# A change to a kernel

A Trainium2 kernel in raw Bass. Each change is traced through the code before it is run; then its result is given, and at the end why.

## The inputs

The reference program's inputs, by name, type and shape:

~~~text
x: float32 [2, 2048, 512]
ctx_1024: float32 [2, 154, 512]
itok_BxS2_4_31999: int32 [2, 154]
ctxb_2048x64: float32 [2, 154, 64]
mask_BxS2_ik0: int32 [2, 154]
L0_xattn_A: float32 [64, 64]
L0_xattn_Bmat: float32 [512, 64]
L0_xattn_Cmat: float32 [64, 512]
L0_xattn_W_in: float32 [512, 512]
L0_xattn_b_in: float32 [512]
L0_xattn_W_qkv: float32 [1536, 512]
L0_xattn_b_qkv: float32 [1536]
L0_xattn_W_o: float32 [512, 512]
L0_xattn_b_o: float32 [512]
L0_xattn_W_prog: float32 [512, 64]
L0_xattn_b_prog: float32 [512]
L0_xattn_g1: float32 [512]
L0_xattn_beta1: float32 [512]
L0_xattn_g2: float32 [512]
L0_xattn_beta2: float32 [512]
L1_xattn_Wq: float32 [512, 1024]
L1_xattn_bq: float32 [1024]
L1_xattn_Wk: float32 [512, 1024]
L1_xattn_bk: float32 [1024]
L1_xattn_Wv: float32 [512, 1024]
L1_xattn_bv: float32 [1024]
L1_xattn_Wo: float32 [1024, 512]
L1_xattn_bo: float32 [512]
L1_xattn_gamma: float32 [512]
L1_xattn_beta: float32 [512]
~~~

## The kernel

This version passes the check below. Parts that the changes do not touch are left out, as marked.

~~~python
from collections import Counter
from contextlib import ExitStack
import concourse.bass as bass
from concourse import mybir
F32 = mybir.dt.float32
F32R = mybir.dt.float32r
I32 = mybir.dt.int32
ALU = mybir.AluOpType
ACT = mybir.ActivationFunctionType
AX_X = mybir.AxisListType.X
P = 128
D = 512
KC = D // P
BATCH, SEQ = 2, 2048
TOKENS = BATCH * SEQ
BLOCK = 512
TILES = BLOCK // P
NBLK = TOKENS // BLOCK
BLK_PER_BATCH = SEQ // BLOCK
SLOTS = 2 * TILES
KEYS = 154
MAIN = P
REM = KEYS - MAIN
GAP = 32
CW = 2 * MAIN + 2 * GAP
HD = 64
PAIRW = 2 * KEYS
SECOND = MAIN + GAP
PW = SECOND + KEYS
STATE = 64
EPS = 1e-5
SCALE = 1.0 / 8.0
MASKED = 3.0e38
NO_KEY = 2.0e38
CHUNK = 16
CHUNKS = SEQ // CHUNK
ROUNDS = 2
SETTLED = 2.0 ** -18
def load_row(row):
    return row.rearrange("(a n) -> a n", a=1).broadcast_to([P, row.shape[0]])
PREV, CUR, NEXT = -1, 0, 1
TURN, AHEAD, VALUES, LOW_X, LOW_CAT, FILL, DRAIN, REFILL, STORE = range(9)
TAIL = (
    dict(ON=(0, DRAIN), OT=(1, REFILL), OL=(2, LOW_CAT), WO=(3, FILL), RD=(4, TURN), RN=(6, DRAIN), ST=(6, STORE),
         YT=(7, REFILL), YL=(8, LOW_CAT), U=(9, FILL)),
    dict(ON=(0, DRAIN), OT=(1, REFILL), OL=(2, LOW_CAT), WO=(3, FILL), RD=(4, LOW_X), RN=(5, DRAIN), ST=(7, STORE)),
)
HEAD = (
    dict(LD=((0, STORE), (0, STORE), (2, STORE), (6, STORE)),
         LN=((0, STORE), (1, STORE), (5, STORE), (8, STORE)),
         BI=((2, STORE), (4, STORE), (7, STORE), (10, STORE)),
         XT=((1, FILL), (3, FILL), (6, FILL), (9, FILL)),
         XL=((2, LOW_X), (4, LOW_X), (8, LOW_X), (10, LOW_X)),
         Q=((10, FILL), (12, FILL), (13, FILL), (16, FILL))),
    dict(LD=((0, STORE), (0, STORE), (0, STORE), (7, STORE)),
         HS=((0, TURN), (1, TURN), (2, TURN), (4, TURN)),
         SS=((4, FILL), (7, FILL), (8, FILL), (10, FILL)),
         XT=((5, FILL), (7, FILL), (8, FILL), (12, FILL)),
         BI=((5, DRAIN), (7, DRAIN), (9, DRAIN), (12, DRAIN)),
         XL=((6, LOW_X), (8, LOW_X), (9, LOW_X), (13, LOW_X)),
         Q=((13, FILL), (17, FILL), (22, FILL), (25, FILL), (29, FILL), (32, FILL), (34, FILL), (36, FILL))),
)
OF_TILE = ("RD", "RN", "ST")
def places(layer):
    pairs = KC if layer == 0 else 2 * KC
    steps = TILES * pairs
    put = [(g - 2, AHEAD, "S", g) for g in range(steps)] + [(g, TURN, "PT", g) for g in range(steps)]
    put += [(g + 1, VALUES, "PV", g) for g in range(steps)]
    for o in range(steps // KC):
        for kind, (step, phase) in TAIL[layer].items():
            if kind not in OF_TILE or layer == 0:
                put.append((KC * (o + 1) + step, phase, kind, o))
            elif o % 2:
                put.append((KC * (o + 1) + step, phase, kind, o // 2))
    for kind, at in HEAD[layer].items():
        put += [(step - steps, phase, kind, j) for j, (step, phase) in enumerate(at)]
    return steps, put
class Plan:
    def __init__(self, steps, put):
        self.steps, self.put = steps, sorted(put, key=lambda x: (x[0], x[1]))
    def start(self):
        early = [(kind, NEXT, idx) for step, _, kind, idx in self.put if step < 0]
        return sorted(early, key=lambda x: ("LD", "HS", "LN").index(x[0]) if x[0] in ("LD", "HS", "LN") else 3)
    def items(self, first=False, last=False):
        at = []
        for rel in (PREV, CUR, NEXT):
            if (rel == PREV and first) or (rel == NEXT and last):
                continue
            for step, phase, kind, idx in self.put:
                here = step + rel * self.steps
                if 0 <= here < self.steps:
                    at.append((here, phase, kind, rel, idx))
        return [(kind, rel, idx) for _, _, kind, rel, idx in sorted(at, key=lambda x: (x[0], x[1]))]
    def end(self):
        return [(kind, CUR, idx) for step, _, kind, idx in self.put if step >= self.steps]
ALSO = {"SS": ("T", "drained"), "XT": ("T",), "OT": ("T",), "YT": ("T",),
        "XL": ("split", "drained"), "OL": ("split", "drained"), "YL": ("split", "drained"),
        "Q": ("G",), "U": ("G", "cat_read"), "WO": ("cat_read",)}
def counted(items, par):
    n = Counter()
    for kind, rel, idx in items:
        n[kind] += 1
        n.update(ALSO.get(kind, ()))
        if kind in ("LD", "ST"):
            n[kind, TILES * ((par + rel) % 2) + idx] += 1
    return n
class Item:
    def __init__(self, kind, blk, par, idx, seen, per=None, trip=0):
        self.kind, self.blk, self.par, self.idx = kind, blk, par, idx
        self.seen, self.per, self.trip = Counter(seen), per or {}, trip
    def done(self, x):
        return self.seen[x] + (self.per[x] * self.trip if self.per.get(x) else 0)
    def side(self, x):
        assert self.per.get(x, 0) % 2 == 0
        return self.seen[x] % 2
    @property
    def batch(self):
        return self.blk // BLK_PER_BATCH
    @property
    def tile(self):
        return self.blk * TILES + self.idx
    @property
    def slot(self):
        return TILES * self.par + self.idx
def walk(eng, plan):
    base = Counter()
    def straight(some, n, par):
        for kind, rel, idx in some:
            yield Item(kind, n + rel, (par + rel) % 2, idx, base)
            base.update(counted([(kind, rel, idx)], par))
    yield from straight(plan.start(), -1, 1)
    yield from straight(plan.items(first=True), 0, 0)
    body = plan.items()
    trips = (NBLK - 2) // 2
    per = counted(body, 1) + counted(body, 0)
    with eng.Fori(0, trips, 1) as i:
        seen = Counter(base)
        for half in range(2):
            n, par = 2 * i + (1 + half), (1 + half) % 2
            for kind, rel, idx in body:
                yield Item(kind, n + rel, (par + rel) % 2, idx, seen, per, i)
                seen.update(counted([(kind, rel, idx)], par))
    for x in per:
        base[x] += per[x] * trips
    yield from straight(plan.items(last=True), NBLK - 1, (NBLK - 1) % 2)
    yield from straight(plan.end(), NBLK - 1, (NBLK - 1) % 2)
def after(eng, sem, value):
    if isinstance(value, int) and value <= 0:
        return
    eng.wait_ge(sem, value)
class Chain:
    def __init__(self, eng, sem):
        self.eng, self.sem, self.n = eng, sem, 0
    def then(self, ins):
        self.n += 1
        ins.then_inc(self.sem, 1)
        self.eng.wait_ge(self.sem, self.n)
def product(nc, out, stationary, moving, start, stop):
    (sh, sl), (mh, ml) = stationary, moving
    nc.tensor.matmul(out, sh, mh, start=start, stop=False)
    nc.tensor.matmul(out, sh, ml, start=False, stop=False)
    return nc.tensor.matmul(out, sl, mh, start=False, stop=stop)
def build(nc, a, y_dram):
    scratch = nc.dram_tensor("x1_dram", (TOKENS, D), F32, kind="Internal").ap()
    with ExitStack() as ctx:
        sb, sem = makers(nc, ctx)
        keep = dict(
            ident=sb("ident", [P, P], F32),
            hu=sb("hu", [P, BATCH, 1 + SEQ], F32),
            aa=sb("aa", [P, STATE], F32),
            cc=sb("cc", [P, D], F32),
            room=sb("room", [P, 3, KC * 2 * D], F32),
            room_in=sem("room_in"),
            bank=[ctx.enter_context(nc.psum_tensor(f"bank{i}", [P, 512], F32)) for i in range(8)],
        )
        with ExitStack() as c0:
            sb0, _ = makers(nc, c0)
            l0 = attention_tensors(sb0, "0", KC)
            l0 |= dict(
                wu=[sb0(f"wu_{x}", [P, KC, P], F32R) for x in ("high", "low")],
                ubias=sb0("ubias", [P, 1], F32),
                mod=sb0("mod", [P, BATCH, D], F32),
            )
            with ExitStack() as cp:
                prepare_layer0(nc, cp, sem, a, keep, l0)
            with ExitStack() as cw:
                run_layer(nc, cw, sem, 0, keep, l0, a["x"], scratch,
                          [a[w].rearrange("(k p) n -> p k n", p=P) for w in ("Wk", "Wv", "Wo")])
        with ExitStack() as c1:
            sb1, _ = makers(nc, c1)
            l1 = attention_tensors(sb1, "1", 2 * KC)
            l1 |= dict(
                mask=sb1("mask", [P, BATCH, 2, KEYS], F32),
                gamma=sb1("gamma", [P, D], F32),
                beta=sb1("beta", [P, D], F32),
            )
            with ExitStack() as cs:
                scan_and_prepare_layer1(nc, cs, sem, a, keep, l1)
            with ExitStack() as cw:
                run_layer(nc, cw, sem, 1, keep, l1, scratch, y_dram)
def makers(nc, ctx):
    sb = lambda name, shape, dt: ctx.enter_context(nc.sbuf_tensor(name, shape, dt))
    sem = lambda name: ctx.enter_context(nc.semaphore(name))
    return sb, sem
def attention_tensors(sb, tag, pairs):
    width = pairs * P
    return dict(
        pairs=pairs,
        wq=[sb(f"wq{tag}_{x}", [P, KC, width], F32R) for x in ("high", "low")],
        wo=[sb(f"wo{tag}_{x}", [P, pairs, D], F32R) for x in ("high", "low")],
        nbq=sb(f"nbq{tag}", [P, pairs], F32),
        kbd=sb(f"kbd{tag}", [P, BATCH, pairs, PAIRW], F32),
        vm=sb(f"vm{tag}", [P, BATCH, width], F32),
        vr=sb(f"vr{tag}", [P, BATCH, pairs, P], F32),
        bo=sb(f"bo{tag}", [P, D], F32),
    )
def evacuate_keys(nc, bank, l, u, bias):
    for e, (main, rem) in enumerate(((0, MAIN), (KEYS + REM, KEYS))):
        rows = slice(HD * e, HD * e + HD)
        nc.scalar.activation(l["kbd"][rows, :, u, main:main + MAIN],
                             bank[rows, 0:2 * MAIN].rearrange("p (b k) -> p b k", b=BATCH),
                             ACT.Identity, bias=bias[rows])
        last = nc.scalar.activation(l["kbd"][rows, :, u, rem:rem + REM],
                                    bank[rows, 2 * MAIN:CW].rearrange("p (b k) -> p b k", b=BATCH)[:, :, 0:REM],
                                    ACT.Identity, bias=bias[rows])
    return last
def evacuate_values(nc, bank, l, group, col):
    if group < BATCH:
        return nc.scalar.activation(l["vm"][:, group, col:col + D], bank[:], ACT.Copy)
    first = col // P
    for b in range(BATCH):
        for e in range(2):
            src = bank[GAP * b:GAP * b + REM, :].rearrange("p (u e d) -> p u e d", e=2, d=HD)[:, :, e, :]
            last = nc.scalar.activation(l["vr"][GAP * e:GAP * e + REM, b, first:first + D // P,
                                                HD * e:HD * e + HD], src, ACT.Copy)
    return last
def context_columns(group):
    return slice(group * MAIN, group * MAIN + (MAIN if group < BATCH else 2 * GAP))
def context_transposes(nc, bank, src, group, ident):
    w = MAIN if group < BATCH else 2 * GAP
    for k in range(KC):
        last = nc.tensor.transpose(bank[:, w * k:w * k + w], src[0:w, group, P * k:P * k + P], ident[0:w, 0:w])
    return last
def split_weight(nc, dve, l_pair, src, done):
    high, low = l_pair
    nc.vector.tensor_copy(high, src).then_inc(done[0], 1)
    done[1] += 1
    dve.wait_ge(done[0], done[1])
    nc.vector.tensor_tensor(low, src, high.bitcast(F32), ALU.subtract).then_inc(done[0], 1)
    done[1] += 1
def prepare_layer0(nc, ctx, sem, a, keep, l0):
    sb, _ = makers(nc, ctx)
    bank, ident = keep["bank"], keep["ident"]
    NQKV = 3 * KC
    nat = keep["room"][:, 0:2, :].rearrange("p a (r n) -> p (a r) n", n=D)
    g1, b1 = sb("g1_row", [P, D], F32), sb("beta1_row", [P, D], F32)
    wt = sb("wt", [P, 4, KC, D], F32)
    product_out = sb("product_out", [P, D], F32)
    vbo = sb("values_bias_through_wo", [P, D], F32)
    wb = sb("wb", [P, NQKV], F32)
    bqkv = sb("bqkv_col", [P, NQKV], F32)
# ... lines 262 to 289 left out
    SMALL = 16 * 14
    block = ctx.enter_context(nc.Block())
    @block.sync
    def _(sp):
        sp.wait_ge(padded, 1)
        for b in range(BATCH):
            sp.dma_start(cx[:, b, :], a["ctx"][b, 0:MAIN, :]).then_inc(ctx_in, 16)
            sp.dma_start(cx[GAP * b:GAP * b + REM, 2, :], a["ctx"][b, MAIN:KEYS, :]).then_inc(ctx_in, 16)
        sp.dma_start(g1[:], load_row(a["g1"])).then_inc(row_in, 16)
        sp.dma_start(b1[:], load_row(a["beta1"])).then_inc(row_in, 16)
        wqkv = a["W_qkv"].rearrange("(m r p) n -> m p r n", p=P, r=KC)
        for m in (1, 2, 0):
            sp.dma_start(nat[:, KC * m:KC * m + KC, :], wqkv[m]).then_inc(w_in[m], 16)
        sp.dma_start(nat[:, NQKV:, :], a["W_o"].rearrange("(r p) n -> p r n", p=P)).then_inc(w_in[3], 16)
# ... lines 304 to 483 left out
def scan_and_prepare_layer1(nc, ctx, sem, a, keep, l1):
    sb, _ = makers(nc, ctx)
    bank, ident, hu, aa = keep["bank"], keep["ident"], keep["hu"], keep["aa"]
    U = l1["pairs"]
    W = U * P
# ... lines 489 to 507 left out
    SMALL = 16 * (4 + 7)
    SCAN_STEPS = ROUNDS * CHUNK
    JOB_BANKS = 5
    FIRST_JOB = 4
    def jobs_after(step):
        if step is None:
            return range((SCAN_STEPS - FIRST_JOB + 1) // 2, len(jobs))
        n, odd = divmod(step - FIRST_JOB, 2)
        return [n] if n >= 0 and not odd and n < len(jobs) else []
    before = hu[:, :, 0:SEQ].rearrange("p b (c s) -> p b c s", s=CHUNK)
# ... lines 518 to 536 left out
    def _(pool):
        nc.gpsimd.memset(cx[0:2 * GAP, 2, :], 0.0).then_inc(padded, 1)
        nc.gpsimd.memset(ones[:], 1.0).then_inc(consts, 1)
        nc.gpsimd.memset(l1["kbd"][:], 0.0).then_inc(zeroed, 1)
        nc.gpsimd.memset(l1["vr"][:], 0.0).then_inc(zeroed, 1)
    @block.tensor
    def _(pe):
        def scan_step(t, s):
            for b in range(BATCH):
                pe.wait_ge(h_ready, BATCH * s + b + 1)
                nc.tensor.matmul(bank[b][0:STATE, 0:CHUNKS], aa[:], before[:, b, :, bass.ds(t, 1)],
                                 start=True, stop=True).then_inc(z_ready, 1)
# ... lines 549 to 590 left out
        def scan_step(t, s):
            for b in range(BATCH):
                act.wait_ge(z_ready, BATCH * s + b + 1)
                nc.scalar.activation(state[0:STATE, b, :, bass.ds(t, 1)], bank[b][0:STATE, 0:CHUNKS].unsqueeze(2),
                                     ACT.Silu).then_inc(h_ready, 1)
# ... lines 596 to 657 left out
def run_layer(nc, ctx, sem, layer, keep, l, src_dram, dst_dram, next_weights=()):
    sb, _ = makers(nc, ctx)
    name = lambda x: f"{x}_l{layer}"
    U = l["pairs"]
# ... lines 662 to 686 left out
    S, PT, O, T, G, W = keep["bank"][0:2], keep["bank"][2], keep["bank"][3], keep["bank"][4:6], keep["bank"][6], keep["bank"][7]
# ... lines 688 to 704 left out
    def _(sp):
        for it in walk(sp, plan):
            if it.kind == "LD":
                if layer == 0:
                    after(sp, s["out_ready"], it.done("RN"))
                else:
                    after(sp, slot_out[it.slot], 16 * it.done(("ST", it.slot)))
                sp.dma_start(ring[:, it.slot, :], src_dram[rows(it), :]).then_inc(slot_in[it.slot], 16)
                if next_weights and isinstance(it.blk, int) and it.blk == 1 and it.idx < 3:
                    sp.dma_start(keep["room"][:, it.idx, :].rearrange("p (k n) -> p k n", n=next_weights[it.idx].shape[2]), next_weights[it.idx]).then_inc(keep["room_in"], 16)
            elif it.kind == "ST":
                sp.wait_ge(s["out_ready"], it.done("ST") + 1)
                if layer == 0:
                    sp.dma_start(dst_dram[rows(it), :], out[:, it.idx % 2, :]).then_inc(slot_out[it.idx % 2], 16)
# ... lines 719 to 723 left out
    def _(pe):
        def transposes(it, chunk):
            after(pe, s["T_drained"], it.done("T") - 1)
            for k in range(KC):
                last = nc.tensor.transpose(T[it.side("T")][:, P * k:P * k + P], chunk(k), ident[:])
            last.then_inc(s[it.kind + "_filled"], 1)
        for it in walk(pe, plan):
            if it.kind == "SS":
                pe.wait_ge(s["hs_ready"], it.done("SS") + 1)
                after(pe, s["T_drained"], it.done("T") - 1)
                nc.tensor.matmul(T[it.side("T")][:], hs[:, it.idx, :], cc[:], start=True, stop=True).then_inc(
                    s["SS_filled"], 1)
            elif it.kind == "XT":
                if layer == 0:
                    pe.wait_ge(s["tile_normed"], it.done("XT") + 1)
                    transposes(it, lambda k: xn[:, it.idx % 2, P * k:P * k + P])
                else:
# ... lines 741 to 765 left out
            elif it.kind == "PV":
# ... lines 767 to 769 left out
                if first:
                    after(pe, s["heads_ready"], it.done("ON"))
                nc.tensor.matmul(O[:, col:col + P], pt[:, side, 2 * P:3 * P],
                                 vr[:, bass.ds(it.batch * (U * P) + u * P, P)], start=first, stop=False)
# ... lines 774 to 777 left out
                last.then_inc(s["pv_done"], 1)
            elif it.kind == "OT":
                pe.wait_ge(s["heads_ready"], it.done("ON"))
                transposes(it, lambda k: heads[:, P * k:P * k + P])
            elif it.kind == "WO":
                part = it.idx % 2 if layer else 0
                pe.wait_ge(s["T_drained"], it.done("drained"))
                if part == 0:
                    tile = it.done("WO") if layer == 0 else it.blk * TILES + it.idx // 2
                    after(pe, s["W_drained"], tile)
                for k in range(KC):
                    last = product(nc, W[:], [x[:, k, :] for x in cat], [w[:, KC * part + k, :] for w in l["wo"]],
                                   start=(k == 0 and part == 0), stop=(k == KC - 1 and (part == 1 or layer == 0)))
                last.then_inc(s["cat_used"], 1)
            elif it.kind == "YT":
                pe.wait_ge(s["out_normed"], it.done("YT") + 1)
                transposes(it, lambda k: yn[:, P * k:P * k + P])
            elif it.kind == "U":
# ... lines 796 to 802 left out
    def _(act):
        bank_T = [t[:].rearrange("p (k c) -> p k c", k=KC) for t in T]
        act.wait_ge(s["pads"], 4)
        for it in walk(act, plan):
            if it.kind in ("XT", "OT", "YT"):
                act.wait_ge(s[it.kind + "_filled"], it.done(it.kind) + 1)
                if it.kind == "XT":
                    after(act, s["G_filled"], it.done("Q"))
                    dst = xt[0][:, :, P * it.idx:P * it.idx + P]
# ... lines 812 to 834 left out
    def _(dve):
        bank_T = [t[:].rearrange("p (k c) -> p k c", k=KC) for t in T]
        def statistics(which, x, step, count, ready):
            nc.vector.bn_stats(stats[:, which, :], x).then_inc(step, 1)
            dve.wait_ge(step, count + 1)
            dve.sem_inc(s["passed_dve"], 1)
            nc.vector.bn_aggr(mv[:, which, :], stats[:, which, :]).then_inc(ready, 1)
        for it in walk(dve, plan):
            if it.kind == "LN":
                dve.wait_ge(slot_in[it.slot], 16 * it.done(("LD", it.slot)))
                after(dve, s["tile_normed"], it.done("LN") - 1)
                statistics(it.idx % 2, ring[:, it.slot, :], s["tile_step"], it.done("LN"), s["tile_stats"])
            elif it.kind == "SS":
                dve.wait_ge(slot_in[it.slot], 16 * it.done(("LD", it.slot)))
                dve.wait_ge(s["SS_filled"], it.done("SS") + 1)
                nc.vector.tensor_tensor(ring[:, it.slot, :], T[it.side("T")][:], ring[:, it.slot, :], ALU.add).then_inc(s["T_drained"], 1)
            elif it.kind in ("XL", "OL", "YL"):
                dve.wait_ge(s["T_high"], it.done("split") + 1)
                high, low = ([x[:, :, P * it.idx:P * it.idx + P] for x in xt] if it.kind == "XL" else [x[:] for x in cat])
                nc.vector.tensor_tensor(low, bank_T[it.side("drained")], high.bitcast(F32), ALU.subtract).then_inc(s["T_drained"], 1)
            elif it.kind == "S":
# ... lines 856 to 873 left out
            elif it.kind == "PT":
                dve.wait_ge(s["pt_filled"], it.done("PT") + 1)
                after(dve, s["pv_done"], it.done("PT") - 1)
                nc.vector.tensor_copy(pt[:, it.idx % 2, :], PT[:, 0:3 * P]).then_inc(s["pt_drained"], 1)
            elif it.kind == "ON":
                dve.wait_ge(s["pv_done"], KC * (it.done("ON") + 1))
                nc.vector.reciprocal(inv[:], sums[:, it.idx % 2, :]).then_inc(s["inverses"], 1)
                dve.wait_ge(s["inverses"], it.done("ON") + 1)
                nc.vector.tensor_tensor(heads[:].rearrange("p (h d) -> p h d", d=HD), O[:].rearrange("p (h d) -> p h d", d=HD),
                                        inv[:].unsqueeze(2).to_broadcast([P, 2 * KC, HD]), ALU.mult).then_inc(s["heads_ready"], 1)
            elif it.kind == "RD":
                tile, x = it.done("RD"), ring[:, it.slot, :]
                dve.wait_ge(s["cat_used"], it.done("cat_read"))
                dve.wait_ge(s["bias_added"], tile + 1)
                nc.vector.tensor_tensor(x, W[:], x, ALU.add).then_inc(s["W_drained"], 1)
            elif it.kind == "RN":
                tile, x = it.done("RN"), ring[:, it.slot, :]
                dve.wait_ge(s["W_drained"], tile + 1)
                after(dve, s["out_normed"], tile)
                statistics(2, x, s["out_step"], tile, s["out_stats"])
    @block.gpsimd
    def _(pool):
# ... lines 896 to 899 left out
        def normalised(which, out, x, step, count, done):
# ... lines 901 to 908 left out
            if layer == 0:
                after(pool, *((s["YT_filled"], it.done("RN")) if which == 2 else (s["XT_filled"], it.done("LN") - 1)))
            pool.sem_inc(s["passed_pool"], 1)
            nc.gpsimd.tensor_scalar(out, x, rstd[:, which, 1:2], rstd[:, which, 0:1], ALU.mult, ALU.add).then_inc(done, 1)
        for it in walk(pool, plan):
# ... lines 914 to 921 left out
            elif it.kind == "HS":
                after(pool, s["SS_filled"], it.done("SS"))
                nc.gpsimd.tensor_copy(hs[:, it.idx, :], hu_flat[:, hu_cols(it)]).then_inc(s["hs_ready"], 1)
            elif it.kind == "RN":
                tile, x = it.done("RN"), ring[:, it.slot, :]
                pool.wait_ge(s["out_stats"], tile + 1)
                normalised(2, yn[:] if layer == 0 else x, x, s["out_rstd"], tile, s["out_normed"])
# ... lines 929 to 938 left out
_INS = {
# ... lines 940 to 947 left out
def kernel(**inputs):
# ... lines 949 to 954 left out
    for short, name in _INS.items():
# ... lines 956 to 959 left out
        args[short] = nc.dram_tensor(f"in_{short}_dram", x.shape, _mybir.dt.from_np(x.dtype), kind="ExternalInput").ap()
    y = nc.dram_tensor("y_dram", (TOKENS, D), _mybir.dt.float32, kind="ExternalOutput").ap()
# ... lines 962 to 965 left out
~~~

## The check

Each version is built for the chip and then run in the instruction-level simulator with its race detector on. The run must end, and the outputs must be finite and agree with the reference within bounds. A version can fail by a data race, a semaphore race, a deadlock, NaN or inf, wrong values, a read of memory that it has not written, or a refusal by the build. The simulator fills memory that was never written with NaN and refuses most reads of bytes that still belong to an earlier tile.

## Change 1, to the kernel above

~~~diff
--- before.py
+++ after.py
@@ -41,24 +41,24 @@
 PREV, CUR, NEXT = -1, 0, 1
 TURN, AHEAD, VALUES, LOW_X, LOW_CAT, FILL, DRAIN, REFILL, STORE = range(9)
 TAIL = (
-    dict(ON=(0, DRAIN), OT=(1, REFILL), OL=(2, LOW_CAT), WO=(3, FILL), RD=(4, TURN), RN=(6, DRAIN), ST=(6, STORE),
-         YT=(7, REFILL), YL=(8, LOW_CAT), U=(9, FILL)),
-    dict(ON=(0, DRAIN), OT=(1, REFILL), OL=(2, LOW_CAT), WO=(3, FILL), RD=(4, LOW_X), RN=(5, DRAIN), ST=(7, STORE)),
+    dict(ON=(0, DRAIN), OT=(2, REFILL), OL=(3, LOW_CAT), WO=(4, FILL), RD=(5, LOW_X), RN=(6, DRAIN), ST=(6, STORE),
+         YT=(8, REFILL), YL=(9, LOW_CAT), U=(10, FILL)),
+    dict(ON=(0, DRAIN), OT=(2, REFILL), OL=(3, LOW_CAT), WO=(4, FILL), RD=(5, LOW_X), RN=(6, DRAIN), ST=(8, STORE)),
 )
 HEAD = (
     dict(LD=((0, STORE), (0, STORE), (2, STORE), (6, STORE)),
          LN=((0, STORE), (1, STORE), (5, STORE), (8, STORE)),
          BI=((2, STORE), (4, STORE), (7, STORE), (10, STORE)),
          XT=((1, FILL), (3, FILL), (6, FILL), (9, FILL)),
-         XL=((2, LOW_X), (4, LOW_X), (8, LOW_X), (10, LOW_X)),
-         Q=((10, FILL), (12, FILL), (13, FILL), (16, FILL))),
-    dict(LD=((0, STORE), (0, STORE), (0, STORE), (7, STORE)),
+         XL=((2, LOW_X), (4, LOW_X), (7, LOW_X), (10, LOW_X)),
+         Q=((11, FILL), (13, FILL), (14, FILL), (15, FILL))),
+    dict(LD=((0, STORE), (0, STORE), (0, STORE), (8, STORE)),
          HS=((0, TURN), (1, TURN), (2, TURN), (4, TURN)),
-         SS=((4, FILL), (7, FILL), (8, FILL), (10, FILL)),
-         XT=((5, FILL), (7, FILL), (8, FILL), (12, FILL)),
+         SS=((4, FILL), (6, FILL), (8, FILL), (11, FILL)),
+         XT=((5, FILL), (7, FILL), (9, FILL), (12, FILL)),
          BI=((5, DRAIN), (7, DRAIN), (9, DRAIN), (12, DRAIN)),
-         XL=((6, LOW_X), (8, LOW_X), (9, LOW_X), (13, LOW_X)),
-         Q=((13, FILL), (17, FILL), (22, FILL), (25, FILL), (29, FILL), (32, FILL), (34, FILL), (36, FILL))),
+         XL=((6, LOW_X), (8, LOW_X), (10, LOW_X), (13, LOW_X)),
+         Q=((14, FILL), (18, FILL), (22, FILL), (26, FILL), (30, FILL), (31, FILL), (34, FILL), (35, FILL))),
 )
 OF_TILE = ("RD", "RN", "ST")
 def places(layer):
~~~

### Trace

1. Hunk by hunk.
 - `TAIL[0]`: OT, OL, WO, YT, YL and U each move one step later. RD goes from (4, TURN) to (5, LOW_X). ON, RN and ST stay. Touched: `heads`, `cat`, banks T, W, G.
 - `TAIL[1]`: OT, OL, WO, RD, RN and ST each move one step later.
 - `HEAD[0]`: XL[2] goes 8→7; Q goes to 11, 13, 14, 15.
 - `HEAD[1]`: LD[3] 7→8; SS becomes 4, 6, 8, 11; XT[2] 8→9; XL[2] 9→10; Q becomes 14, 18, 22, 26, 30, 31, 34, 35. Touched: ring slots, T, G, `xt`.
 No shape, tensor or semaphore is added. The waits use counts taken from the same `walk`.

2. Layer 0, bank T. There are 16 steps, with tail bases 4, 8, 12, 16. Do fills and drains keep one order, as `T[it.side("T")]` and `bank_T[it.side("drained")]` need?
 - Fills modulo 16: YT1@0, XT0@1, OT3@2, XT1@3, YT2@4, XT2@6, OT0@6 (REFILL after FILL), YT3@8, XT3@9, OT1@10, YT0@12, OT2@14.
 - Drains: YL1@1, XL0@2, OL3@3, XL1@4, YL2@5, XL2@7 (LOW_X), OL0@7 (LOW_CAT), YL3@9, XL3@10, OL1@11, YL0@13, OL2@15.
 The sequences match. XL2's move to step 7 keeps it ahead of OL0. At most XT2 and OT0 are outstanding together, and `after(pe, s["T_drained"], it.done("T") - 1)` permits two. Twelve fills per block keep the parity.

3. Layer 0, `cat`. Do writer and reader still alternate? OT0@6, WO0@8 FILL, YT3@8 REFILL, U3@10 FILL, OT1@10 REFILL, WO1@12, YT0@12, U0@14, OT2@14, WO2@0, YT1@0, U1@2, OT3@2, WO3@4, YT2@4, U2@6, OT0@6. Each reader comes before the next writer. The scalar queue's own wait is in a left-out part. WO waits `T_drained >= it.done("drained")`, which includes OL one step earlier.

4. Could `heads` be overwritten before the later OT reads it? OT(o) is at b+2 and ON(o+1) at b+4. ON waits `pv_done >= KC * (it.done("ON") + 1)`, whose last PV stands at b+4 VALUES on the PE queue, behind OT(o). The Trainium skill's TensorE page states that matmuls complete in program order, and a transpose is a matmul. That count therefore implies the transposes have finished, in both layers. At OT, `it.done("ON")` is o+1 because ON(o+1) has not come yet.

5. Layer 0, W and the residual. WO(o) is at b+4 FILL, RD(o) at b+5 LOW_X, and WO(o+1) at b+8.
 - At RD, `done("cat_read")` includes WO(o), so `cat_used` covers the finished product.
 - WO(o+1) waits `W_drained >= done("WO")`, which is o+1 for a block counted from zero; RD(o) provides it.
 - RN at b+6 waits `W_drained >= tile + 1`.
 - `yn`: the pool waits `YT_filled >= done("RN")`. YT(o-1) is at b+4, ahead of RN(o) at b+6, and needs only RN(o-1). No cycle.

6. Layer 0 loads. LD for the block after next-to-last uses the slots of two blocks before and waits `out_ready >= done("RN")`. RN stands at 10, 14, 2, 6 DRAIN and LD at 0, 0, 2, 6 STORE. LD2 and LD3 come behind their RN in the same step. These places did not move.

7. Layer 0 Q. XL3@10 precedes Q0@11. First-tile reads S0..S3 of the next block are at 14, 15, 16, 17 AHEAD; the Qs are at 11, 13, 14, 15. Last-tile reads of the old values, S12..S15, are at 10, 11, 12, 13, each before the matching Q, even if only one set of four is kept.
 Bank G at step 14 holds U0 (CUR) and Q2 (NEXT), in that order on every queue; a stable sort gives it. The old table paired the same items at step 13.
 XT0@1 waits `G_filled >= done("Q")`; Q3@15 is before it, so `xt` is not overwritten early. The PE lines for Q and S are left out.

8. Start of layer 0. Q3 is now at -1, so `start()` emits it: LD×4, LN×4, then XT0, XL0, XT1, XL1, XT2, XL2, XT3, XL3, Q0, Q1, S0, Q2, S1, Q3. Pool LN(2) needs `XT_filled >= 1`, and XT0 needs only `tile_normed >= 1`. DVE LN(3) needs `tile_normed >= 2`, which comes before XL0 is required. XT2 then needs `T_drained >= 1` from XL0. It advances. Block 0 does not emit Q3 again, since `items` takes CUR only for steps from 0 up.

9. Layer 1, bank T, 32 steps.
 - Fills: OT7@2, SS0@4, XT0@5, SS1@6, OT0@6, XT1@7, SS2@8, XT2@9, OT1@10, SS3@11, XT3@12, OT2@14, then OT every fourth step.
 - Drains: OL7@3, SS0@4, XL0@6, SS1@6, OL0@7, XL1@8, SS2@8, XL2@10, OL1@11, SS3@11, XL3@13, OL2@15.
 These match: 16 fills, an even count.
 OT0 now falls between SS1 and XT1. Does XT1 still see the ring after SS1's add? The wait is left out, but at XT1 both `done("T")` and `done("drained")` already include SS1 and OL0. OL0 needs only OT0 and a finished WO7@4, so neither form of wait would close a cycle.

10. `hs` and bias. HS3@4 TURN precedes SS0@4 FILL, so `SS_filled >= done("SS")` asks only for the previous block. BI is at 5, 7, 9, 12 DRAIN and XT at 5, 7, 9, 12 FILL, so each XT is counted before its BI.

11. Layer 1 stores and loads. ST of tiles 0..3 is at 16, 24, 32, 40, that is, the next block's 0 and 8 for the last two. LD is at 0, 0, 0, 8 STORE. Does LD2 tie with ST2 the wrong way round? `for rel in (PREV, CUR, NEXT)` appends the PREV store first and the sort is stable, so `done(("ST", it.slot))` includes it. LD3 at 8 is likewise behind ST3. Had LD3 stayed at 7, its count would have missed ST3; the hunk moves it. The load waits on `slot_out` for the full 16, which the Trainium skill's DMA page gives as the only value proving that the data has landed. SS3@11 comes after LD3@8.

12. Layer 1, W. Parts for tile t are at 8t+8 and 8t+12, RD at 8t+13, and the next part 0 at 8t+16. Part 0 waits `W_drained >= it.blk * TILES + it.idx // 2`, met by RD(t-1) at 8t+5. RD's `cat_read` includes part 1. RN at 8t+14 and ST at 8t+16 follow. `cat`: OT at b+2, WO at b+4, OT again at b+6.

13. Layer 1 Q. XL3@13 precedes Q0@14. S0..S7 of the next block are at 30..37; Q is at 14, 18, 22, 26, 30, 31, 34, 35, each earlier. XT0@5 follows Q7@3. Old reads S24..S31 are at 22..29, so Q0 and Q1 precede the old reads of pairs 0 and 1. The old table did this sooner (13, 17), so storage must go beyond eight. With ten places, Q2@22 FILL would replace what S24@22 AHEAD last read, and later Qs have more room. The exact count is not printed, but no newly advanced Q (31, 35) gets ahead of a last read at ten places or more. `start()` emits Q0..Q5; Q6 and Q7 fall in block 0 at 2 and 3.

14. Weighing. No printed wait loses its increment, and every order between fill and drain is kept. The riskiest new access is the layer 1 LD2 into the slot whose ST2 now shares step 0. The line `after(sp, slot_out[it.slot], 16 * it.done(("ST", it.slot)))`, with PREV first in `items`, closes it. What remains is the hidden Q and S code. The forecast is a pass.

Verdict before the run: it passes the check (chance of passing: 91 in 100).

### Result

The version passed the check.

## Why change 1 passed

A near version failed with a data race:

~~~text
RaceCondition: Single-core race (core 0)
READ(catT_high_l0) without proper synchronization with prior op WRITE(catT_high_l0) which is Activation instruction #94, but this READ is only synchronized with Activation instructions through #93.
Prior Instruction I-2866 : ACT Activation wait:S[OT_filled_l0]>=1 out=[dt.float32r@catT_high_l0_set:[[512, 128], [1, 512]]] in=[dt.float32@bank5_set:[[512, 128], [1, 512]], 0, 1, 0] func=ActivationFunctionType.Copy  update:S[T_high_l0]++1
[cut]
~~~

From that version to this one:

~~~diff
--- before.py
+++ after.py
@@ -51,5 +51,5 @@
          BI=((2, STORE), (4, STORE), (7, STORE), (10, STORE)),
          XT=((1, FILL), (3, FILL), (6, FILL), (9, FILL)),
-         XL=((2, LOW_X), (4, LOW_X), (8, LOW_X), (10, LOW_X)),
+         XL=((2, LOW_X), (4, LOW_X), (7, LOW_X), (10, LOW_X)),
          Q=((11, FILL), (13, FILL), (14, FILL), (15, FILL))),
     dict(LD=((0, STORE), (0, STORE), (0, STORE), (8, STORE)),
~~~

Bank T is filled and drained by count. An OL waits `dve.wait_ge(s["T_high"], it.done("split") + 1)`, so the k-th split in DVE order must belong to the k-th transpose fill (XT, OT or YT; an SS fill has no split). Moving OT to `(2, REFILL)` puts OT0 at layer 0 step 6, behind XT2 at step 6 FILL, and OL0 at step 7 LOW_CAT. `(7, LOW_X)` sorts XL2 before OL0, which restores the order XT2, OT0 / XL2, OL0.

The near version kept `(8, LOW_X)`. OL0 then ran before XL2, and its count was met by the high part of XT2. The message fits: the read of `catT_high_l0` is ordered only through Activation #93, while the write of the `OT_filled_l0>=1` item is #94. That #93 is XT2's copy is likely, since the message does not name it. `bank_T[it.side("drained")]` would also have picked the other bank (that result not run). In the kernel before the change, OT0 stood at step 5 and OL0 at step 6, ahead of XT2 at 6 and XL2 at 8, so `(8, LOW_X)` was safe. The rule, that a counted wait names an item only if both queues keep one order, comes from the code; the message confirms it.

On a chip. No chip run of this version is shown, and a pass in the simulator leaves that open.

The trace in hindsight. The forecast was right. Step 2 decided it: it listed fills and drains modulo 16 and noted that XL2's move to step 7 "keeps it ahead of OL0". Step 8 is false in its list: "LN×4, then XT0, XL0, XT1, XL1" and onward omits the four BI items, which `start()` also emits because their places 2, 4, 7, 10 less 16 are negative. Step 9 is loose where it says that at XT1 both `done("T")` and `done("drained")` include OL0: by `ALSO`, OL counts in "split" and "drained" only, and `done("T")` includes OT0 instead. The other step numbers recount correctly. Step 13 rested on a guess, "With ten places", and steps 3, 7 and 9 each touched waits that are left out. The pass settles for the simulator that the hidden Q, S and XT lines tolerate the new places. It does not show the size of the Q storage.

To carry over. When a schedule table is shifted and waits or bank sides come from running counts, list all fills and all drains of each shared bank modulo the block, phases included, and check that the two sequences match item by item.
